# A change to a kernel

A Trainium2 kernel in raw Bass. Each change is traced through the code before it is run; then its result is given, and at the end why.

## The inputs

The reference program's inputs, by name, type and shape:

~~~text
x: float32 [128, 64, 256]
cond_256: float32 [128, 64]
L0_cond_weight: float32 [256]
L0_cond_bias: float32 [256]
L0_cond_lin_w: float32 [256, 64]
L0_cond_lin_b: float32 [256]
L1_cond_attn_gamma_w: float32 [256, 64]
L1_cond_attn_beta_w: float32 [256, 64]
L1_cond_W_q: float32 [256, 256]
L1_cond_W_k: float32 [256, 256]
L1_cond_W_v: float32 [256, 256]
L1_cond_W_o: float32 [256, 256]
L1_cond_attn_alpha_w: float32 [256, 64]
L1_cond_ffn_gamma_w: float32 [256, 64]
L1_cond_ffn_beta_w: float32 [256, 64]
L1_cond_gate_w: float32 [1024, 256]
L1_cond_hidden_w: float32 [1024, 256]
L1_cond_out_w: float32 [256, 1024]
L1_cond_out_b: float32 [256]
L1_cond_ffn_alpha_w: float32 [256, 64]
~~~

## The kernel

This version passes the check below. Parts that the changes do not touch are left out, as marked.

~~~python
from contextlib import ExitStack
import concourse.bass as bass
from concourse import mybir
ALU = mybir.AluOpType
ACT = mybir.ActivationFunctionType
F32 = mybir.dt.float32
F32R = mybir.dt.float32r
AX_X = mybir.AxisListType.X
P = 128
BATCH, SEQ, D = 128, 64, 256
HEADS, DH, HID, COND = 16, 16, 1024, 64
TOKENS = BATCH * SEQ
KT = D // P
HT = HID // P
BLK = 512
TILES = BLK // P
NBLK = TOKENS // BLK
PART = BLK // 2
PSEQ = PART // SEQ
NPART = 2 * NBLK
HALF = P // 2
NC = 4
VW = 2 * DH
SCALE = (HEADS / D) ** 0.5
LN_EPS, RMS_EPS = 1e-5, 1e-6
SHIFT, A_GAMMA, A_BETA, A_ALPHA, F_GAMMA, F_BETA, F_ALPHA = range(7)
WQ, WK, WV, WO = range(4)
LN_W, LN_B, LIN_B, OUT_B = range(4)
RES = 5
FFN_AT = 12
FIRST_SLOT = -8
FFN_STEPS = 4 * NPART
LAST_SLOT = FFN_AT + FFN_STEPS + 2
WCHUNK = 12
SPLITS = {-4: (0, 1), -3: (2,), -2: (3,), 0: (4,), 1: (5,), 2: (6,), 3: (7,), 4: (8,), 5: (9,), 6: (10,), 7: (11,)}
OUT_W_AT = -1
QUAD = 32
def conditioned_block(nc, x, cond_t, mod_w, feat_vecs, attn_w, gate_w, hidden_w, out_w, identity, head_mask, out_t):
    with ExitStack() as ctx:
        def sb(name, shape, dt=F32):
            return ctx.enter_context(nc.sbuf_tensor(name, shape, dt))
        def sem(name):
            return ctx.enter_context(nc.semaphore(name))
        psum = ctx.enter_context(nc.psum_tensor("psum", [P, 8, BLK], F32))
        bank = [psum[:, i] for i in range(8)]
        gate_bank, hidden_bank, y_bank = bank[0], bank[1], bank[2]
        turn_bank, norm_bank, work = bank[0], bank[1], bank[7]
        score_bank = bank[3:7]
        scores = psum[:, 3:7, 0:2 * SEQ].rearrange("p r (a k) -> p r a k", k=SEQ)
        attended_t = psum[:, 3:7, 2 * SEQ:4 * SEQ].rearrange("p s (h t) -> p h s t", h=2)
        mod = sb("mod", [P, 7, KT, BATCH])
        vecs = sb("vecs", [P, 4, KT])
        w_sq = sb("w_sq", [P, KT])
        ident = sb("ident", [P, P])
        mean_col = sb("mean_col", [P, 1])
        minus_half = sb("minus_half", [P, TILES])
        mask = sb("mask", [P, 4])
        pair = sb("pair", [P, 2])
        shift_vec = sb("shift_vec", [P, KT])
        scaled_bias = sb("scaled_bias", [P, KT])
        w_hi = sb("w_hi", [P, 4, KT, D], F32R)
        w_lo = sb("w_lo", [P, 4, KT, D], F32R)
# ... lines 63 to 75 left out
        xn_lo = sb("xn_lo", [P, KT, PART], F32R)
        q_heads = sb("q_heads", [P, 2, KT, PSEQ, SEQ])
        w_raw = sb("w_raw", [P, 4 * KT * D])
        k_heads = sb("k_heads", [P, 2, KT, PSEQ, 2 * SEQ])
        v_diag = sb("v_diag", [P, 2, PSEQ, 2 * NC, VW])
        least = [sb(f"least{i}", [P, 8]) for i in range(2)]
        row_sum = [sb(f"row_sum{i}", [P, 8]) for i in range(2)]
        inv_sum = [sb(f"inv_sum{i}", [P, 8]) for i in range(2)]
        probs = [sb(f"probs{i}", [P, 8 * SEQ]) for i in range(2)]
        probsT = [sb(f"probsT{i}", [P, NC * P]) for i in range(2)]
        att_hi = sb("att_hi", [P, 2, PART], F32R)
        att_lo = sb("att_lo", [P, 2, PART], F32R)
# ... lines 88 to 100 left out
        mod_stage = k_heads[0:COND].rearrange("p a b c d -> p (a b c d)")
        cond_sb = probs[0]
        loaded, mod_loaded, attn_loaded = sem("loaded"), sem("mod_loaded"), sem("attn_loaded")
        half_loaded, rest_loaded = sem("half_loaded"), sem("rest_loaded")
# ... lines 105 to 117 left out
        k_mm, k_out, q_mm, q_out, v_mm, v_out = (sem("k_mm"), sem("k_out"), sem("q_mm"), sem("q_out"),
                                                 sem("v_mm"), sem("v_out"))
        scored, least_made = sem("scored"), sem("least_made")
        scores_read, exp_made = sem("scores_read"), sem("exp_made")
        sum_made, inv_sum_made, probs_made = sem("sum_made"), sem("inv_sum_made"), sem("probs_made")
        probs_turned, probsT_out, attended = sem("probs_turned"), sem("probsT_out"), sem("attended")
        att_hi_made, att_lo_made, wo_mm = sem("att_hi_made"), sem("att_lo_made"), sem("wo_mm")
# ... lines 125 to 131 left out
        def is_part(m):
            return 0 <= m < NPART
        def is_seq(g):
            return 0 <= g < BATCH
        def is_step(f):
            return 0 <= f < FFN_STEPS
        def wide(g):
            return g < FFN_AT and g % 2 == 0
        def is_group(grp):
            return is_part(grp + 2) or is_part(grp - 2)
        def norm_step(s):
            return 3 if s == -2 else 2 if s == -1 else s % PSEQ
        def norm_cols(grp, n):
            return slice(0 if is_part(grp + 2) else 2 * n, 4 * n if is_part(grp - 2) else 2 * n)
        def part_mod(row, m):
            return mod[:, row, :, m * PSEQ:(m + 1) * PSEQ].unsqueeze(3).broadcast_to([P, KT, PSEQ, SEQ])
        def kt_mod(row, kt, m):
            return mod[:, row, kt, m * PSEQ:(m + 1) * PSEQ].unsqueeze(2).broadcast_to([P, PSEQ, SEQ])
        def by_seq(ap):
            return ap.rearrange("p (s t) -> p s t", t=SEQ)
        def kt_by_seq(ap):
            return ap.rearrange("p k (s t) -> p k s t", t=SEQ)
        def res_part(m):
            return x_res[:, m // 2 % RES, :, m % 2 * PART:(m % 2 + 1) * PART]
        def proj_bank(w, m):
            return y_bank if m == 0 and w in (WQ, WV) else work
        def by_kt(ap):
            return ap.rearrange("p (k c) -> p k c", k=KT)
        def mod_bank(i, width):
            return bank[(0, 2, 3, 4)[i // 4]][:, i % 4 * P:i % 4 * P + width]
        def split_cols(w, i):
            return w[:, i].rearrange("p k d -> p (k d)")
        def raw_weight(i):
            return w_raw[:, i * KT * D:(i + 1) * KT * D]
        def ffn_cols(w, c):
            return w[:].rearrange("p w c -> p (w c)")[:, c * BLK:(c + 1) * BLK]
        def raw_cols(c):
            return ffn_raw[c // 4 % 2][:, c % 4 * BLK:(c % 4 + 1) * BLK]
        @block.sync
        def _(sp):
            def load_x(b):
                sp.dma_start(xin[b % 2][:], x[b * BLK:(b + 1) * BLK, :].rearrange("(t p) d -> p t d", p=P)
                             ).then_inc(x_loaded[b % 2], 16)
            def load_half(i):
                sp.dma_start(xin[0][:, 2 * i:2 * i + 2], x[i * PART:(i + 1) * PART, :].rearrange("(t p) d -> p t d", p=P)
                             ).then_inc(half_loaded if i == 0 else x_loaded[0], 16)
            def load_mod(first, last, signal):
                sp.dma_start(mod_stage[:, first * D:last * D].rearrange("p (w d) -> p w d", d=D),
                             mod_w[first:last].rearrange("w c d -> c w d")).then_inc(signal, 16)
            def store(m):
                sp.wait_ge(y_made, m + 1)
                sp.dma_start(out_t.rearrange("(k p) c -> p k c", p=P)[:, :, m * PART:(m + 1) * PART], res_part(m)
                             ).then_inc(stored[m // 2 % RES], 16)
            sp.dma_start(cond_sb[0:COND, 0:BATCH], cond_t).then_inc(mod_loaded, 16)
            load_mod(SHIFT, A_BETA, mod_loaded)
            load_half(0)
            sp.dma_start(ident[:], identity).then_inc(loaded, 16)
            sp.dma_start(vecs[:], feat_vecs).then_inc(loaded, 16)
            sp.dma_start(mask[:], head_mask).then_inc(loaded, 16)
# ... lines 191 to 212 left out
        def _(pe):
            def three_pass(out, stat_hi, stat_lo, mov_hi, mov_lo, first, last):
                pe.matmul(out, stat_hi, mov_hi, start=first, stop=False)
                pe.matmul(out, stat_hi, mov_lo, start=False, stop=False)
                return pe.matmul(out, stat_lo, mov_hi, start=False, stop=last)
            def modulation(first, rows):
                for i in range(first * KT, (first + rows) * KT):
                    row, kt = i // KT, i % KT
                    mm = pe.matmul(mod_bank(i, P), mod_stage[:, row * D + kt * P:row * D + (kt + 1) * P],
                                   cond_sb[0:COND, 0:BATCH], start=True, stop=True)
                mm.then_inc(mod_mm, 1)
            def norm_bank_read(j, grp):
                if j == 0 and is_part(grp + 2):
                    pe.wait_ge(res_made, 2 * (grp + 2) + 2)
                if j == 1 and is_group(grp):
                    pe.wait_ge(ms_out, grp + 3)
                if j == 2 and is_part(grp + 2):
                    pe.wait_ge(scaled_a, grp + 3)
                if j == 2 and is_part(grp - 2):
                    pe.wait_ge(scaled_f, grp - 1)
            def norm_bank_free(s):
                norm_bank_read(norm_step(s - 1), (s - 1) // PSEQ)
                if s - FFN_AT >= 1:
                    pe.wait_ge(prod_made, min(s - FFN_AT, FFN_STEPS))
            def turn_x(m):
                pe.wait_ge(x_normed, m + 1)
                for i in range(2):
                    for kt in range(KT):
                        mm = pe.transpose(norm_bank[:, kt * PART + i * P:kt * PART + (i + 1) * P],
                                          xin[m // 2 % 2][:, m % 2 * 2 + i, kt * P:(kt + 1) * P], ident[:])
                mm.then_inc(x_turned, 1)
            def mean_squares(grp):
                if is_part(grp + 2):
                    pe.wait_ge(sq_sum_a, grp + 3)
                    for i in range(2):
                        mm = pe.matmul(norm_bank[:, i:i + 1], square_sum_a[:, i * P:(i + 1) * P], mean_col[:],
                                       start=True, stop=True)
                if is_part(grp - 2):
                    pe.wait_ge(sq_sum_f, grp - 1)
                    for i in range(2):
                        mm = pe.matmul(norm_bank[:, 2 + i:3 + i], square_sum_f[:, i * P:(i + 1) * P], mean_col[:],
                                       start=True, stop=True)
                mm.then_inc(ms_mm, 1)
            def spread_inverses(grp):
                pe.wait_ge(inv_made, grp + 3)
                cols = norm_cols(grp, 1)
                for i in range(cols.start, cols.stop):
                    mm = pe.transpose(norm_bank[:, i * P:(i + 1) * P], mean_sq[:, i:i + 1].broadcast_to([P, P]),
                                      ident[:])
                mm.then_inc(inv_spread, 1)
            def project(w, m):
                out = proj_bank(w, m)
                for mt in range(KT):
                    for kt in range(KT):
                        mm = three_pass(out[:, mt * PART:(mt + 1) * PART], w_hi[:, w, kt, mt * P:(mt + 1) * P],
                                        w_lo[:, w, kt, mt * P:(mt + 1) * P], xn_hi[:, kt], xn_lo[:, kt],
                                        kt == 0, kt == KT - 1)
                return mm
            def keys(m):
                if m == 0:
# ... lines 273 to 281 left out
            def queries(m):
                if m >= 1:
                    pe.wait_ge(k_out, m + 1)
                project(WQ, m).then_inc(q_mm, 1)
            def values(m):
                pe.wait_ge(q_out, m + 1)
                for t in range(2):
                    tok = slice(t * P, (t + 1) * P)
                    for kt in range(KT):
                        mm = three_pass(proj_bank(WV, m)[:, t * D:(t + 1) * D], xn_hi[:, kt, tok], xn_lo[:, kt, tok],
                                        w_hi[:, WV, kt], w_lo[:, WV, kt], kt == 0, kt == KT - 1)
                mm.then_inc(v_mm, 1)
            def attention_out(m):
                pe.wait_ge(att_lo_made, m + 1)
                pe.wait_ge(v_out, min(m + 3, NPART))
                if m + 3 > NPART:
                    pe.wait_ge(gated_a_made, m)
                for mt in range(KT):
                    for hh in range(2):
                        mm = three_pass(work[:, mt * PART:(mt + 1) * PART], w_hi[:, WO, hh, mt * P:(mt + 1) * P],
                                        w_lo[:, WO, hh, mt * P:(mt + 1) * P], att_hi[:, hh], att_lo[:, hh],
                                        hh == 0, hh == 1)
                mm.then_inc(wo_mm, 1)
            def score_banks_free(s):
                if is_seq(s - 1):
                    pe.wait_ge(scores_read, s)
                if s % PSEQ == 3 and is_part(s // PSEQ - 1):
                    pe.wait_ge(att_lo_made, s // PSEQ)
            def score(g):
                m, j = g // PSEQ, g % PSEQ
                if j == 0:
                    pe.wait_ge(q_out, m + 1)
                if g == 0:
                    pe.wait_ge(mod_out, 4)
                for kt in range(KT):
                    for r in range(4):
                        rows = slice(r * QUAD, (r + 1) * QUAD)
                        mm = pe.matmul(score_bank[r][kt * SEQ:(kt + 1) * SEQ, 0:2 * SEQ], q_heads[rows, m % 2, kt, j],
                                       k_heads[rows, m % 2, kt, j], start=True, stop=True)
                mm.then_inc(scored, 1)
            def turn_probs(g):
                pe.wait_ge(probs_made, g + 1)
                if g >= 1:
                    pe.wait_ge(probsT_out, g)
                if g + 2 - FFN_AT >= 1:
                    pe.wait_ge(act_made, g + 2 - FFN_AT)
                for r in range(4):
                    mm = pe.transpose(turn_bank[:, r * P:(r + 1) * P], probs[g % 2][:, r * P:(r + 1) * P], ident[:])
                mm.then_inc(probs_turned, 1)
            def times_values(g):
                m, j = g // PSEQ, g % PSEQ
                if j == 0:
                    pe.wait_ge(v_out, m + 1)
                pe.wait_ge(probsT_out, g + 1)
                for hh in range(2):
                    for c in range(NC):
                        at = (2 * hh + c % 2) * P + c // 2 * SEQ
                        mm = pe.matmul(score_bank[j][c * VW:(c + 1) * VW, (2 + hh) * SEQ:(3 + hh) * SEQ],
                                       v_diag[:, m % 2, j, 2 * c + hh], probsT[g % 2][:, at:at + SEQ],
                                       start=True, stop=True)
                mm.then_inc(attended, 1)
            def up(out, which, t, m):
                for kt in range(KT):
                    cols = slice(kt * HID + t * P, kt * HID + (t + 1) * P)
                    mm = three_pass(out, ffn_hi[:, which, cols], ffn_lo[:, which, cols], xf_hi[m % 2][:, kt],
                                    xf_lo[m % 2][:, kt], kt == 0, kt == KT - 1)
                return mm
            def gate(f):
                m, q = f // PSEQ, f % PSEQ
                if f == 0:
                    pe.wait_ge(ffn_lo_made, WCHUNK)
                if q == 0:
                    pe.wait_ge(lo_f, m + 1)
                if f >= 1:
                    pe.wait_ge(act_made, f)
                if is_seq(f + FFN_AT - 2):
                    pe.wait_ge(probsT_out, f + FFN_AT - 1)
                for u in range(2):
                    mm = up(gate_bank[:, u * PART:(u + 1) * PART], 0, 2 * q + u, m)
                mm.then_inc(gate_mm, 1)
            def hidden(f):
                m, q = f // PSEQ, f % PSEQ
                if f >= 1:
                    pe.wait_ge(prod_made, f)
                norm_bank_read(norm_step(f + FFN_AT), (f + FFN_AT) // PSEQ)
                for u in range(2):
                    mm = up(hidden_bank[:, u * PART:(u + 1) * PART], 1, 2 * q + u, m)
                mm.then_inc(hidden_mm, 1)
            def down(f):
                m, q = f // PSEQ, f % PSEQ
# ... lines 372 to 376 left out
                for mt in range(KT):
                    for u in range(2):
# ... lines 379 to 382 left out
                        if q == 0 and mt == 0 and u == 0:
                            pe.matmul(by_kt(y_bank), ffn_hi[:, 2, cols],
                                      prod_hi[f % 2][:].rearrange("p (b c) -> p b c", b=3)[:, 0:3:2],
                                      start=True, stop=False)
                        else:
                            pe.matmul(out, ffn_hi[:, 2, cols], hi, start=False, stop=False)
                        pe.matmul(out, ffn_hi[:, 2, cols], prod_lo[f % 2][:, tok], start=False, stop=False)
                        mm = pe.matmul(out, ffn_lo[:, 2, cols], hi, start=False,
                                       stop=q == 3 and mt == KT - 1 and u == 1)
                mm.then_inc(out_mm, 1)
            pe.wait_ge(mod_loaded, 16 * 2)
            modulation(SHIFT, 2)
            pe.wait_ge(loaded, 16 * 3)
            pe.wait_ge(consts_set, 1)
            for s in range(FIRST_SLOT, LAST_SLOT):
                grp, j, f = s // PSEQ, s % PSEQ, s - FFN_AT
                if is_seq(s - 2):
                    turn_probs(s - 2)
                score_banks_free(s)
                if is_seq(s - 3):
                    times_values(s - 3)
                if is_seq(s):
                    score(s)
                norm_bank_free(s)
                if j == 0 and is_part(grp + 2):
                    turn_x(grp + 2)
                if norm_step(s) == 1 and is_group(grp) and s >= 0:
                    mean_squares(grp)
                if norm_step(s) == 2 and is_group(grp) and s >= -4:
                    spread_inverses(grp)
                if s == FIRST_SLOT + 1:
                    mean_squares(grp)
                if s == FIRST_SLOT + 2:
                    spread_inverses(grp)
                if s == FIRST_SLOT + 1:
                    pe.wait_ge(rest_loaded, 16)
                    modulation(A_BETA, 2)
                if s == FIRST_SLOT + 2:
                    modulation(F_GAMMA, 3)
                if s == 0:
                    values(0)
                if j == 0 and is_part(grp + 1):
                    keys(grp + 1)
                if j == 1 and is_part(grp + 1):
                    queries(grp + 1)
                if s == FIRST_SLOT + 5:
                    mean_squares(grp)
                if j == 2 and 1 <= grp + 1 < NPART:
                    values(grp + 1)
                if j == 3 and is_part(grp - 1):
                    attention_out(grp - 1)
                if is_step(f):
                    gate(f)
                    hidden(f)
                if is_step(f - 1):
                    down(f - 1)
        @block.vector
        def _(dve):
            def token_stats(b, t):
                if t == 0:
                    dve.wait_ge(x_loaded[b % 2], 16 * (b // 2 + 1))
                    if b >= 1:
                        dve.wait_ge(var_made, b + 1)
                op = dve.bn_stats(stats[:, t], xin[b % 2][:, t])
                if t == TILES - 1:
                    op.then_inc(stats_made, 1)
# ... lines 449 to 463 left out
            def half_stats(i):
                dve.wait_ge(half_loaded if i == 0 else x_loaded[0], 16)
                for t in (2 * i, 2 * i + 1):
                    op = dve.bn_stats(stats[:, t], xin[0][:, t])
                op.then_inc(stats_made, 1)
                merge_stats(0, i + 1, slice(2 * i, 2 * i + 2))
            def normalise_half(b, i, no):
                dve.wait_ge(rstd_made, no)
                for t in (2 * i, 2 * i + 1):
                    op = dve.tensor_scalar(xin[b][:, t], xin[b][:, t], mean[b][:, t:t + 1], rstd[b][:, t:t + 1],
                                           ALU.subtract, ALU.mult)
                op.then_inc(x_normed, 1)
            def make_residual(m):
                b = m // 2
                if m == 0:
                    dve.wait_ge(shift_made, 3)
                if b == 3:
                    dve.wait_ge(ffn_lo_made, WCHUNK)
                if m % 2 == 0 and b >= RES:
                    dve.wait_ge(stored[b % RES], 16 * 2 * (b // RES))
                dve.wait_ge(x_turned, m + 1)
                for kt in range(KT):
                    dve.scalar_tensor_tensor(out=by_seq(res_part(m)[:, kt]), in0=by_seq(norm_bank[:, kt * PART:(kt + 1) * PART]),
                                             scalar=w_sq[:, kt:kt + 1], in1=kt_mod(SHIFT, kt, m),
                                             op0=ALU.mult, op1=ALU.add).then_inc(res_made, 1)
            def find_least(g):
                dve.wait_ge(scored, g + 1)
                if g >= 2:
                    dve.wait_ge(scores_read, g - 1)
                dve.tensor_reduce(least[g % 2][:].rearrange("p (r a) -> p r a", r=4), scores, AX_X, ALU.min
                                  ).then_inc(least_made, 1)
            def centre(g):
                dve.wait_ge(least_made, g + 1)
                if g >= 2:
                    dve.wait_ge(probs_turned, g - 1)
                dve.tensor_tensor(probs[g % 2][:].rearrange("p (r a k) -> p r a k", r=4, k=SEQ), scores,
                                  least[g % 2][:].rearrange("p (r a) -> p r a", r=4).unsqueeze(3)
                                  .broadcast_to([P, 4, 2, SEQ]), ALU.subtract).then_inc(scores_read, 1)
            def invert_sums(g):
                if wide(g):
                    dve.wait_ge(exp_made, sum(wide(i) for i in range(g + 1)))
                else:
                    dve.wait_ge(scores_read, g + 1)
                dve.tensor_reduce(row_sum[g % 2][:], probs[g % 2][:].rearrange("p (h k) -> p h k", k=SEQ), AX_X,
                                  ALU.add).then_inc(sum_made, 1)
                dve.wait_ge(sum_made, g + 1)
                if g >= 2:
                    dve.wait_ge(probs_made, g - 1)
                dve.reciprocal(inv_sum[g % 2][:], row_sum[g % 2][:]).then_inc(inv_sum_made, 1)
            def attended_lo(m):
                dve.wait_ge(att_hi_made, m + 1)
                dve.tensor_tensor(kt_by_seq(att_lo[:]), attended_t, kt_by_seq(att_hi[:].bitcast(F32)), ALU.subtract
                                  ).then_inc(att_lo_made, 1)
            def gate_attention(m):
                if m == 0:
                    dve.wait_ge(mod_out, 4)
                dve.wait_ge(wo_mm, m + 1)
                if m >= 1:
                    dve.wait_ge(resid_made, m)
                dve.tensor_tensor(kt_by_seq(gated_a[:]), kt_by_seq(by_kt(work)), part_mod(A_ALPHA, m), ALU.mult
                                  ).then_inc(gated_a_made, 1)
            def mean_squares_out(grp):
                dve.wait_ge(ms_mm, grp + 3)
                if grp >= -1:
                    dve.wait_ge(inv_spread, grp + 2)
                cols = norm_cols(grp, 1)
                dve.tensor_scalar(mean_sq[:, cols], norm_bank[:, cols], RMS_EPS, None, ALU.add).then_inc(ms_out, 1)
            def scale_by_rms(normed, first):
                return dve.tensor_tensor(normed[:], normed[:],
                                         norm_bank[:, first:first + PART].unsqueeze(1).broadcast_to([P, KT, PART]),
                                         ALU.mult)
            def scale_a(m):
                dve.wait_ge(inv_spread, m + 1)
                dve.wait_ge(gamma_a, m + 1)
                scale_by_rms(normed_a, 0).then_inc(scaled_a, 1)
            def scale_f(m):
                dve.wait_ge(inv_spread, m + 5)
                dve.wait_ge(gamma_f, m + 1)
                scale_by_rms(normed_f, PART).then_inc(scaled_f, 1)
            def ffn_split_lo(m):
                dve.wait_ge(hi_f, m + 1)
                dve.tensor_tensor(xf_lo[m % 2][:], normed_f[:], xf_hi[m % 2][:].bitcast(F32), ALU.subtract
                                  ).then_inc(lo_f, 1)
            def activate(f):
                dve.wait_ge(tanh_made, f + 1)
                if f >= 1:
                    dve.wait_ge(prod_made, f)
                dve.scalar_tensor_tensor(out=act_gate, in0=tanh[:], scalar=1.0, in1=gate_bank,
                                         op0=ALU.add, op1=ALU.mult).then_inc(act_made, 1)
            def product(f):
                dve.wait_ge(act_made, f + 1)
                dve.wait_ge(hidden_mm, f + 1)
                if f >= 1:
                    dve.wait_ge(prod_lo_made, f)
                dve.tensor_tensor(prod, hidden_bank, act_gate, ALU.mult).then_inc(prod_made, 1)
            def product_lo(f):
                dve.wait_ge(prod_hi_made, f + 1)
                if f >= 2:
                    dve.wait_ge(out_mm, f - 1)
                dve.tensor_tensor(prod_lo[f % 2][:], prod, prod_hi[f % 2][:, 0:BLK].bitcast(F32), ALU.subtract
                                  ).then_inc(prod_lo_made, 1)
# ... lines 565 to 574 left out
            def split_ffn_weights(c):
                dve.wait_ge(ffn_hi_made, c + 1)
                dve.scalar_tensor_tensor(out=ffn_cols(ffn_lo, c), in0=raw_cols(c), scalar=1.0 if c < 8 else 0.5,
                                         in1=ffn_cols(ffn_hi, c).bitcast(F32), op0=ALU.mult, op1=ALU.subtract
                                         ).then_inc(ffn_lo_made, 1)
            def split_attention_weights(w):
                dve.wait_ge(w_hi_made, w + 1)
                dve.tensor_tensor(split_cols(w_lo, w), raw_weight(w), split_cols(w_hi, w).bitcast(F32), ALU.subtract
                                  ).then_inc(w_lo_made, 1)
# ... lines 584 to 590 left out
            normalise_half(0, 0, 1)
            dve.wait_ge(shift_made, 2)
            dve.wait_ge(mod_out, 1)
            for kt in range(KT):
                op = dve.tensor_scalar(mod[:, SHIFT, kt], mod[:, SHIFT, kt], vecs[:, LN_W, kt:kt + 1],
                                       shift_vec[:, kt:kt + 1], ALU.mult, ALU.add)
            op.then_inc(shift_made, 1)
            half_stats(1)
            for s in range(FIRST_SLOT, LAST_SLOT):
                grp, j, f = s // PSEQ, s % PSEQ, s - FFN_AT
                if is_step(f - 1):
                    product_lo(f - 1)
                if is_seq(s):
                    find_least(s)
                    if wide(s):
                        centre(s)
                if j == 0 and is_part(grp + 2):
                    make_residual(grp + 2)
                if j == 1 and is_group(grp):
                    mean_squares_out(grp)
                if norm_step(s) == 2 and is_part(grp + 2):
                    scale_a(grp + 2)
                if j == 2 and is_part(grp - 1):
                    attended_lo(grp - 1)
                if j == 2 and is_part(grp - 2):
                    scale_f(grp - 2)
                if j == 1 and is_part(grp - 4):
                    gate_ffn(grp - 4)
# ... lines 619 to 636 left out
                if is_step(f):
                    activate(f)
                if is_seq(s):
                    invert_sums(s)
                if is_step(f):
# ... lines 642 to 649 left out
        def _(act):
            def square_a(m):
                act.wait_ge(res_made, 2 * m + 2)
                if m >= 1:
                    act.wait_ge(sq_sum_a, m)
                act.activation(squares_a[:], res_part(m), ACT.Square).then_inc(squared_a, 1)
            def square_f(m):
                act.wait_ge(resid_made, m + 1)
                if m >= 1:
                    act.wait_ge(sq_sum_f, m)
                act.activation(squares_f[:], res_part(m), ACT.Square).then_inc(squared_f, 1)
            def split_hi_a(m):
                act.wait_ge(xn_a, m + 1)
                if m >= 1:
                    act.wait_ge(v_mm, m)
                act.activation(xn_hi[:], normed_a[:], ACT.Copy).then_inc(hi_a, 1)
            def split_hi_f(m):
                act.wait_ge(xn_f, m + 1)
                if m >= 2:
                    act.wait_ge(hidden_mm, PSEQ * (m - 1))
                act.activation(xf_hi[m % 2][:], normed_f[:], ACT.Copy).then_inc(hi_f, 1)
            def keys_out(m):
                act.wait_ge(k_mm, m + 1)
                if m >= 2:
                    act.wait_ge(scored, PSEQ * (m - 1))
                for a in range(2):
                    op = act.activation(k_heads[:, m % 2, :, :, a * SEQ:(a + 1) * SEQ], kt_by_seq(by_kt(work)),
                                        ACT.Copy, scale=pair[:, a:a + 1])
                op.then_inc(k_out, 1)
            def queries_out(m):
                act.wait_ge(q_mm, m + 1)
                if m >= 2:
                    act.wait_ge(scored, PSEQ * (m - 1))
                act.activation(q_heads[:, m % 2].rearrange("p k s t -> p (k s t)"), proj_bank(WQ, m), ACT.Copy, scale=-SCALE
                               ).then_inc(q_out, 1)
            def values_out(m):
# ... lines 686 to 688 left out
                for s in range(2):
                    for ho in range(2):
                        src = proj_bank(WV, m)[s * HALF:(s + 1) * HALF].rearrange("p (t c w) -> p t c w", t=2, w=VW)
                        dst = v_diag[ho * HALF:(ho + 1) * HALF, m % 2].rearrange("p (t s) c w -> p t s c w", s=2)
                        op = act.activation(dst[:, :, s, :, ho * DH:(ho + 1) * DH],
                                            src[:, :, :, ho * DH:(ho + 1) * DH], ACT.Copy)
                op.then_inc(v_out, 1)
            def exponentials(g):
                if wide(g):
                    act.wait_ge(scores_read, g + 1)
                    act.activation(probs[g % 2][:], probs[g % 2][:], ACT.Exp, scale=-1.0).then_inc(exp_made, 1)
                    return
                act.wait_ge(least_made, g + 1)
                if g % PSEQ == 2 and is_part(g // PSEQ - 1):
                    act.wait_ge(att_lo_made, g // PSEQ)
                if g >= 2:
                    act.wait_ge(probs_turned, g - 1)
                for h in range(8):
                    op = act.activation(probs[g % 2][:, h * SEQ:(h + 1) * SEQ], scores[:, h // 2, h % 2], ACT.Exp,
                                        bias=least[g % 2][:, h:h + 1], scale=-1.0)
                op.then_inc(scores_read, 1)
            def probs_out(g):
                act.wait_ge(probs_turned, g + 1)
                if g >= 2:
                    act.wait_ge(attended, g - 1)
                act.activation(probsT[g % 2][:], turn_bank, ACT.Copy).then_inc(probsT_out, 1)
            def attended_hi(m):
                g = PSEQ * (m + 1) + 2
                act.wait_ge(attended, PSEQ * (m + 1))
                if is_seq(g):
                    act.wait_ge(scores_read if wide(g) else least_made, g + 1)
                if m >= 1:
                    act.wait_ge(wo_mm, m)
                act.activation(kt_by_seq(att_hi[:]), attended_t, ACT.Copy).then_inc(att_hi_made, 1)
            def half_tanh(f):
                act.wait_ge(gate_mm, f + 1)
                if f >= 1:
                    act.wait_ge(act_made, f)
                act.activation(tanh[:], gate_bank, ACT.Tanh, scale=0.5).then_inc(tanh_made, 1)
            def product_hi(f):
                act.wait_ge(prod_made, f + 1)
                if f >= 2:
                    act.wait_ge(out_mm, f - 1)
                act.activation(prod_hi[f % 2][:, 0:BLK], prod, ACT.Copy).then_inc(prod_hi_made, 1)
            def split_ffn_weights(c):
                if c % 8 == 0:
                    act.wait_ge(ffn_loaded, 32 + 2 * c)
                act.activation(ffn_cols(ffn_hi, c), raw_cols(c), ACT.Copy,
                               scale=1.0 if c < 8 else 0.5).then_inc(ffn_hi_made, 1)
            def mod_rows(rows, first):
                width = (rows.stop - rows.start) * KT * P
                act.activation(mod[:, rows].rearrange("p w k s -> p (w k s)"), mod_bank(first, width), ACT.Copy
                               ).then_inc(mod_out, 1)
            def split_attention_weights():
                act.wait_ge(attn_loaded, 16)
                for w in (WQ, WK, WV, WO):
                    act.activation(split_cols(w_hi, w), raw_weight(w), ACT.Copy).then_inc(w_hi_made, 1)
            act.wait_ge(consts_set, 1)
            act.activation(probsT[0][:, 0:1], mean_col[:], ACT.Tanh)
            act.wait_ge(loaded, 16 * 3)
            act.wait_ge(mod_mm, 1)
            for kt in range(KT):
                op = act.activation(mod[:, SHIFT, kt], mod_bank(kt, P), ACT.Tanh, bias=vecs[:, LIN_B, kt:kt + 1])
            op.then_inc(mod_out, 1)
            mod_rows(slice(A_GAMMA, A_GAMMA + 1), 2)
            act.wait_ge(v_cleared, 1)
            act.activation(prod_hi[0][:, BLK:], v_diag[:].rearrange("p a s c w -> p (a s c w)")[:, 0:PART], ACT.Copy
                           ).then_inc(zeros_made, 1)
            act.wait_ge(pairs_made, 1)
            for s in range(FIRST_SLOT, LAST_SLOT):
                grp, j, f = s // PSEQ, s % PSEQ, s - FFN_AT
                if is_seq(s - 2):
                    probs_out(s - 2)
                if s == 0:
                    split_hi_a(1)
                if j == 0 and is_part(grp - 2):
                    square_f(grp - 2)
                if j == 0 and is_part(grp + 2):
                    square_a(grp + 2)
                if s == FIRST_SLOT:
                    split_attention_weights()
                    act.wait_ge(mod_mm, 2)
                    mod_rows(slice(A_BETA, A_ALPHA + 1), 4)
                if j == 2 and is_part(grp - 1):
                    attended_hi(grp - 1)
                if j == 3 and is_part(grp + 2) and s != -1:
                    split_hi_a(grp + 2)
                if j == 3 and is_part(grp - 2):
                    split_hi_f(grp - 2)
                if s == FIRST_SLOT + 3:
                    act.wait_ge(mod_mm, 3)
                    act.activation(mod[:, F_GAMMA:F_BETA + 1].rearrange("p w k s -> p (w k s)"),
                                   mod_bank(8, 4 * P), ACT.Copy)
                    mod_rows(slice(F_ALPHA, F_ALPHA + 1), 12)
                if is_seq(s):
                    exponentials(s)
                if is_step(f):
# ... lines 786 to 803 left out
        def _(pool):
            def token_rstd(b):
                pool.wait_ge(var_made, b + 2)
                pool.tensor_tensor(rstd[b % 2][:], rstd[b % 2][:], minus_half[:], ALU.pow).then_inc(rstd_made, 1)
            def half_rstd(i):
                tiles = slice(2 * i, 2 * i + 2)
                pool.wait_ge(var_made, i + 1)
                pool.tensor_tensor(rstd[0][:, tiles], rstd[0][:, tiles], minus_half[:, tiles], ALU.pow
                                   ).then_inc(rstd_made, 1)
            def inverse_rms(grp):
                pool.wait_ge(ms_out, grp + 3)
                cols = norm_cols(grp, 1)
                pool.tensor_tensor(mean_sq[:, cols], mean_sq[:, cols], minus_half[:, cols], ALU.pow
                                   ).then_inc(inv_made, 1)
            def sum_squares_a(m):
                pool.wait_ge(squared_a, m + 1)
                if m >= 1:
                    pool.wait_ge(ms_mm, m)
                pool.tensor_tensor(square_sum_a[:], squares_a[:, 0], squares_a[:, 1], ALU.add).then_inc(sq_sum_a, 1)
            def sum_squares_f(m):
                pool.wait_ge(squared_f, m + 1)
                if m >= 1:
                    pool.wait_ge(ms_mm, m + 4)
                pool.tensor_tensor(square_sum_f[:], squares_f[:, 0], squares_f[:, 1], ALU.add).then_inc(sq_sum_f, 1)
# ... lines 828 to 835 left out
            def apply_beta_a(m):
                if m == 0:
                    pool.wait_ge(mod_out, 3)
                pool.wait_ge(scaled_a, m + 1)
                pool.tensor_tensor(kt_by_seq(normed_a[:]), kt_by_seq(normed_a[:]), part_mod(A_BETA, m), ALU.add
                                   ).then_inc(xn_a, 1)
            def split_lo_a(m):
                pool.wait_ge(hi_a, m + 1)
                pool.tensor_tensor(xn_lo[:], normed_a[:], xn_hi[:].bitcast(F32), ALU.subtract).then_inc(lo_a, 1)
# ... lines 845 to 852 left out
            def apply_beta_f(m):
                pool.wait_ge(scaled_f, m + 1)
                pool.tensor_tensor(kt_by_seq(normed_f[:]), kt_by_seq(normed_f[:]), part_mod(F_BETA, m), ALU.add
                                   ).then_inc(xn_f, 1)
            def normalise_tokens(b, t):
                if t == 0:
                    pool.wait_ge(rstd_made, b + 2)
                op = pool.tensor_scalar(xin[b % 2][:, t], xin[b % 2][:, t], mean[b % 2][:, t:t + 1],
                                        rstd[b % 2][:, t:t + 1], ALU.subtract, ALU.mult)
                if t % 2 == 1:
                    op.then_inc(x_normed, 1)
            def normalise_probs(g):
                pool.wait_ge(inv_sum_made, g + 1)
                by_head = probs[g % 2][:].rearrange("p (h k) -> p h k", k=SEQ)
                pool.tensor_tensor(by_head, by_head, inv_sum[g % 2][:].unsqueeze(2).broadcast_to([P, 8, SEQ]), ALU.mult
                                   ).then_inc(probs_made, 1)
            def add_attention(m):
                pool.wait_ge(gated_a_made, m + 1)
                pool.tensor_tensor(res_part(m), res_part(m), gated_a[:], ALU.add).then_inc(resid_made, 1)
            def add_ffn(m):
                pool.wait_ge(gated_f_made, m + 1)
                pool.tensor_tensor(res_part(m), res_part(m), gated_f, ALU.add).then_inc(y_made, 1)
            pool.memset(mean_col[:], 1.0 / D)
            pool.memset(minus_half[:], -0.5).then_inc(consts_set, 1)
            pool.memset(v_diag[:], 0.0).then_inc(v_cleared, 1)
            pool.wait_ge(consts_set, 1)
            half_rstd(0)
            for s in range(FIRST_SLOT, LAST_SLOT):
                grp, j, f = s // PSEQ, s % PSEQ, s - FFN_AT
                if is_seq(s - 1):
                    normalise_probs(s - 1)
                if s == 0:
                    split_lo_a(1)
                if j == 0 and is_part(grp - 2):
                    sum_squares_f(grp - 2)
                if j == 0 and is_part(grp + 2):
                    sum_squares_a(grp + 2)
                    if s == FIRST_SLOT:
                        half_rstd(1)
                    apply_gamma_a(grp + 2)
                if j == 0 and is_part(grp - 2):
                    apply_gamma_f(grp - 2)
                if j == 1 and is_group(grp):
                    inverse_rms(grp)
                if j == 2 and is_part(grp - 2):
                    apply_beta_f(grp - 2)
                if norm_step(s) == 2 and is_part(grp + 2):
                    apply_beta_a(grp + 2)
                if j == 3 and is_part(grp + 2) and s != -1:
                    split_lo_a(grp + 2)
                if j == 0 and grp % 2 == 1 and 1 <= (grp + 3) // 2 < NBLK:
                    token_rstd((grp + 3) // 2)
                if grp % 2 == 1 and 2 <= (grp + 3) // 2 < NBLK:
                    normalise_tokens((grp + 3) // 2, j)
                if j == 3 and is_part(grp - 1):
                    add_attention(grp - 1)
                if j == 1 and is_part(grp - 4):
                    add_ffn(grp - 4)
def kernel(**inputs):
    import numpy as np
    import concourse.bacc as bacc
    from concourse import mybir as mb
    from concourse.bass_utils import run_bass_kernel_spmd
    a = {k: np.asarray(v) for k, v in inputs.items()}
    f = {k[len("L1_cond_"):]: v for k, v in a.items() if k.startswith("L1_cond_")}
    by_partition = lambda v: v.reshape(KT, P).T
    split_heads = lambda w: w.reshape(2, 2, 2, 2, DH, D)
    wv = split_heads(f["W_v"]).transpose(0, 2, 1, 3, 4, 5).reshape(D, D)
    wo = split_heads(f["W_o"].T).transpose(1, 0, 2, 3, 4, 5).reshape(D, D)
    mod_rows = [a["L0_cond_lin_w"], f["attn_gamma_w"], f["attn_beta_w"], f["attn_alpha_w"],
                f["ffn_gamma_w"], f["ffn_beta_w"], f["ffn_alpha_w"]]
    features = np.arange(P)
    arrays = {
        "x": a["x"].reshape(TOKENS, D),
        "cond_t": a["cond_256"].T,
        "mod_w": np.stack([w.T for w in mod_rows]),
        "feat_vecs": np.stack([by_partition(v) for v in
                               (a["L0_cond_weight"], a["L0_cond_bias"], a["L0_cond_lin_b"], f["out_b"])], axis=1),
        "attn_w": np.stack([f["W_q"].T, f["W_k"].T, wv.T, wo]),
        "gate_w": f["gate_w"].T,
        "hidden_w": f["hidden_w"].T,
        "out_w": f["out_w"].T,
        "identity": np.eye(P, dtype=np.float32),
        "head_mask": (features[:, None] % HALF // DH == np.arange(4)[None, :]).astype(np.float32),
    }
    nc = bacc.Bacc("TRN2", target_bir_lowering=False, num_devices=1)
    args, feeds = [], {}
    for name, v in arrays.items():
        v = np.ascontiguousarray(v)
        feeds[f"{name}_dram"] = v
        args.append(nc.dram_tensor(f"{name}_dram", v.shape, mb.dt.from_np(v.dtype), kind="ExternalInput").ap())
    args.append(nc.dram_tensor("out_t_dram", (D, TOKENS), F32, kind="ExternalOutput").ap())
    conditioned_block(nc, *args)
    r = run_bass_kernel_spmd(nc, [feeds], core_ids=[0])
    got = r.results[0]["out_t_dram"]
    return np.ascontiguousarray(got.T).reshape(BATCH, SEQ, D)
~~~

## The check

Each version is built for the chip and then run in the instruction-level simulator with its race detector on. The run must end, and the outputs must be finite and agree with the reference within bounds. A version can fail by a data race, a semaphore race, a deadlock, NaN or inf, wrong values, a read of memory that it has not written, or a refusal by the build. The simulator fills memory that was never written with NaN and refuses most reads of bytes that still belong to an earlier tile.

## Change 1, to the kernel above

~~~diff
--- before.py
+++ after.py
@@ -46,8 +46,9 @@
         gate_bank, hidden_bank, y_bank = bank[0], bank[1], bank[2]
         turn_bank, norm_bank, work = bank[0], bank[1], bank[7]
         score_bank = bank[3:7]
-        scores = psum[:, 3:7, 0:2 * SEQ].rearrange("p r (a k) -> p r a k", k=SEQ)
-        attended_t = psum[:, 3:7, 2 * SEQ:4 * SEQ].rearrange("p s (h t) -> p h s t", h=2)
+        scores = [psum[:, 3:7, i * P:(i + 1) * P].rearrange("p r (a k) -> p r a k", k=SEQ) for i in range(2)]
+        attended_t = psum[:, 3:7, 2 * P:3 * P].rearrange("p s (h t) -> p h s t", h=2)
+        odd_turned = psum[:, 3:7, 3 * P:4 * P]
         mod = sb("mod", [P, 7, KT, BATCH])
         vecs = sb("vecs", [P, 4, KT])
         w_sq = sb("w_sq", [P, KT])
@@ -305,8 +306,10 @@
             def score_banks_free(s):
                 if is_seq(s - 1):
                     pe.wait_ge(scores_read, s)
-                if s % PSEQ == 3 and is_part(s // PSEQ - 1):
-                    pe.wait_ge(att_lo_made, s // PSEQ)
+                if is_seq(s - 3):
+                    pe.wait_ge(probsT_out, s - 2)
+                if s % PSEQ == 0 and is_part(s // PSEQ - 2):
+                    pe.wait_ge(att_lo_made, s // PSEQ - 1)
             def score(g):
                 m, j = g // PSEQ, g % PSEQ
                 if j == 0:
@@ -316,17 +319,16 @@
                 for kt in range(KT):
                     for r in range(4):
                         rows = slice(r * QUAD, (r + 1) * QUAD)
-                        mm = pe.matmul(score_bank[r][kt * SEQ:(kt + 1) * SEQ, 0:2 * SEQ], q_heads[rows, m % 2, kt, j],
+                        mm = pe.matmul(score_bank[r][kt * SEQ:(kt + 1) * SEQ, g % 2 * P:(g % 2 + 1) * P], q_heads[rows, m % 2, kt, j],
                                        k_heads[rows, m % 2, kt, j], start=True, stop=True)
                 mm.then_inc(scored, 1)
             def turn_probs(g):
                 pe.wait_ge(probs_made, g + 1)
-                if g >= 1:
-                    pe.wait_ge(probsT_out, g)
-                if g + 2 - FFN_AT >= 1:
+                if g % 2 == 0 and g + 2 - FFN_AT >= 1:
                     pe.wait_ge(act_made, g + 2 - FFN_AT)
                 for r in range(4):
-                    mm = pe.transpose(turn_bank[:, r * P:(r + 1) * P], probs[g % 2][:, r * P:(r + 1) * P], ident[:])
+                    out = turn_bank[:, r * P:(r + 1) * P] if g % 2 == 0 else odd_turned[:, r]
+                    mm = pe.transpose(out, probs[g % 2][:, r * P:(r + 1) * P], ident[:])
                 mm.then_inc(probs_turned, 1)
             def times_values(g):
                 m, j = g // PSEQ, g % PSEQ
@@ -336,7 +338,7 @@
                 for hh in range(2):
                     for c in range(NC):
                         at = (2 * hh + c % 2) * P + c // 2 * SEQ
-                        mm = pe.matmul(score_bank[j][c * VW:(c + 1) * VW, (2 + hh) * SEQ:(3 + hh) * SEQ],
+                        mm = pe.matmul(score_bank[j][c * VW:(c + 1) * VW, (4 + hh) * SEQ:(5 + hh) * SEQ],
                                        v_diag[:, m % 2, j, 2 * c + hh], probsT[g % 2][:, at:at + SEQ],
                                        start=True, stop=True)
                 mm.then_inc(attended, 1)
@@ -354,7 +356,7 @@
                     pe.wait_ge(lo_f, m + 1)
                 if f >= 1:
                     pe.wait_ge(act_made, f)
-                if is_seq(f + FFN_AT - 2):
+                if f % 2 == 0 and is_seq(f + FFN_AT - 2):
                     pe.wait_ge(probsT_out, f + FFN_AT - 1)
                 for u in range(2):
                     mm = up(gate_bank[:, u * PART:(u + 1) * PART], 0, 2 * q + u, m)
@@ -396,18 +398,22 @@
             pe.wait_ge(consts_set, 1)
             for s in range(FIRST_SLOT, LAST_SLOT):
                 grp, j, f = s // PSEQ, s % PSEQ, s - FFN_AT
-                if is_seq(s - 2):
-                    turn_probs(s - 2)
-                score_banks_free(s)
-                if is_seq(s - 3):
-                    times_values(s - 3)
-                if is_seq(s):
-                    score(s)
-                norm_bank_free(s)
+                if s % 2 == 0:
+                    if is_seq(s - 2):
+                        turn_probs(s - 2)
+                    score_banks_free(s)
+                    if is_seq(s - 1):
+                        turn_probs(s - 1)
+                    for g in (s - 4, s - 3):
+                        if is_seq(g):
+                            times_values(g)
+                    for g in (s, s + 1):
+                        if is_seq(g):
+                            score(g)
+                if norm_step(s) != 1 or s < 0:
+                    norm_bank_free(s)
                 if j == 0 and is_part(grp + 2):
                     turn_x(grp + 2)
-                if norm_step(s) == 1 and is_group(grp) and s >= 0:
-                    mean_squares(grp)
                 if norm_step(s) == 2 and is_group(grp) and s >= -4:
                     spread_inverses(grp)
                 if s == FIRST_SLOT + 1:
@@ -431,6 +437,9 @@
                     values(grp + 1)
                 if j == 3 and is_part(grp - 1):
                     attention_out(grp - 1)
+                if norm_step(s) == 1 and is_group(grp) and s >= 0:
+                    norm_bank_free(s)
+                    mean_squares(grp)
                 if is_step(f):
                     gate(f)
                     hidden(f)
@@ -487,16 +496,16 @@
                                              scalar=w_sq[:, kt:kt + 1], in1=kt_mod(SHIFT, kt, m),
                                              op0=ALU.mult, op1=ALU.add).then_inc(res_made, 1)
             def find_least(g):
-                dve.wait_ge(scored, g + 1)
+                dve.wait_ge(scored, g + 2 - g % 2)
                 if g >= 2:
                     dve.wait_ge(scores_read, g - 1)
-                dve.tensor_reduce(least[g % 2][:].rearrange("p (r a) -> p r a", r=4), scores, AX_X, ALU.min
+                dve.tensor_reduce(least[g % 2][:].rearrange("p (r a) -> p r a", r=4), scores[g % 2], AX_X, ALU.min
                                   ).then_inc(least_made, 1)
             def centre(g):
                 dve.wait_ge(least_made, g + 1)
                 if g >= 2:
                     dve.wait_ge(probs_turned, g - 1)
-                dve.tensor_tensor(probs[g % 2][:].rearrange("p (r a k) -> p r a k", r=4, k=SEQ), scores,
+                dve.tensor_tensor(probs[g % 2][:].rearrange("p (r a k) -> p r a k", r=4, k=SEQ), scores[g % 2],
                                   least[g % 2][:].rearrange("p (r a) -> p r a", r=4).unsqueeze(3)
                                   .broadcast_to([P, 4, 2, SEQ]), ALU.subtract).then_inc(scores_read, 1)
             def invert_sums(g):
@@ -600,10 +609,12 @@
                 grp, j, f = s // PSEQ, s % PSEQ, s - FFN_AT
                 if is_step(f - 1):
                     product_lo(f - 1)
-                if is_seq(s):
-                    find_least(s)
-                    if wide(s):
-                        centre(s)
+                if s % 2 == 0:
+                    for g in (s, s + 1):
+                        if is_seq(g):
+                            find_least(g)
+                            if wide(g):
+                                centre(g)
                 if j == 0 and is_part(grp + 2):
                     make_residual(grp + 2)
                 if j == 1 and is_group(grp):
@@ -699,24 +710,31 @@
                     act.activation(probs[g % 2][:], probs[g % 2][:], ACT.Exp, scale=-1.0).then_inc(exp_made, 1)
                     return
                 act.wait_ge(least_made, g + 1)
-                if g % PSEQ == 2 and is_part(g // PSEQ - 1):
+                if g % PSEQ >= 2 and is_part(g // PSEQ - 1):
                     act.wait_ge(att_lo_made, g // PSEQ)
                 if g >= 2:
                     act.wait_ge(probs_turned, g - 1)
                 for h in range(8):
-                    op = act.activation(probs[g % 2][:, h * SEQ:(h + 1) * SEQ], scores[:, h // 2, h % 2], ACT.Exp,
+                    op = act.activation(probs[g % 2][:, h * SEQ:(h + 1) * SEQ], scores[g % 2][:, h // 2, h % 2], ACT.Exp,
                                         bias=least[g % 2][:, h:h + 1], scale=-1.0)
                 op.then_inc(scores_read, 1)
+            def score_minima_found(g):
+                if is_seq(g + 1):
+                    act.wait_ge(least_made, g + 2)
+                    if wide(g) or wide(g + 1):
+                        act.wait_ge(scores_read, g + 1 + wide(g + 1))
             def probs_out(g):
                 act.wait_ge(probs_turned, g + 1)
                 if g >= 2:
                     act.wait_ge(attended, g - 1)
-                act.activation(probsT[g % 2][:], turn_bank, ACT.Copy).then_inc(probsT_out, 1)
+                if g % 2 == 1:
+                    score_minima_found(g + 1)
+                act.activation(probsT[g % 2][:].rearrange("p (r c) -> p r c", r=4),
+                               odd_turned if g % 2 == 1 else turn_bank.rearrange("p (r c) -> p r c", r=4), ACT.Copy
+                               ).then_inc(probsT_out, 1)
             def attended_hi(m):
-                g = PSEQ * (m + 1) + 2
                 act.wait_ge(attended, PSEQ * (m + 1))
-                if is_seq(g):
-                    act.wait_ge(scores_read if wide(g) else least_made, g + 1)
+                score_minima_found(PSEQ * (m + 1) + 2)
                 if m >= 1:
                     act.wait_ge(wo_mm, m)
                 act.activation(kt_by_seq(att_hi[:]), attended_t, ACT.Copy).then_inc(att_hi_made, 1)
@@ -757,7 +775,7 @@
             act.wait_ge(pairs_made, 1)
             for s in range(FIRST_SLOT, LAST_SLOT):
                 grp, j, f = s // PSEQ, s % PSEQ, s - FFN_AT
-                if is_seq(s - 2):
+                if s % 2 == 0 and is_seq(s - 2):
                     probs_out(s - 2)
                 if s == 0:
                     split_hi_a(1)
@@ -769,6 +787,8 @@
                     split_attention_weights()
                     act.wait_ge(mod_mm, 2)
                     mod_rows(slice(A_BETA, A_ALPHA + 1), 4)
+                if s % 2 == 0 and is_seq(s - 1):
+                    probs_out(s - 1)
                 if j == 2 and is_part(grp - 1):
                     attended_hi(grp - 1)
                 if j == 3 and is_part(grp + 2) and s != -1:
@@ -879,7 +899,7 @@
             half_rstd(0)
             for s in range(FIRST_SLOT, LAST_SLOT):
                 grp, j, f = s // PSEQ, s % PSEQ, s - FFN_AT
-                if is_seq(s - 1):
+                if s % 2 == 1 and is_seq(s - 1):
                     normalise_probs(s - 1)
                 if s == 0:
                     split_lo_a(1)
@@ -908,6 +928,8 @@
                     add_attention(grp - 1)
                 if j == 1 and is_part(grp - 4):
                     add_ffn(grp - 4)
+                if s % 2 == 1 and is_seq(s):
+                    normalise_probs(s)
 def kernel(**inputs):
     import numpy as np
     import concourse.bacc as bacc
~~~

### Trace

1. The hunks in order:
   - Views: `scores` becomes two views, columns 0:128 and 128:256 of banks 3-6. `attended_t` moves to 256:384, and `odd_turned` takes 384:512.
   - `score_banks_free`: gains a `probsT_out` wait. The `att_lo_made` wait moves to s%4==0.
   - `score`: the output column now depends on g%2.
   - `turn_probs`: loses the `probsT_out` wait, and odd g writes `odd_turned`.
   - `times_values`: writes columns (4+hh)*64.
   - `gate`: waits for `probsT_out` only on even f.
   - PE loop: attention work runs in pairs on even slots.
   - PE loop: `mean_squares` moves behind projections, with its `norm_bank_free`.
   - `find_least` and `centre`: use views by parity and run in pairs.
   - ACT: `exponentials` gets a wider wait, `score_minima_found` is new, `probs_out` runs in pairs, `attended_hi` uses the new helper.
   - Pool: odd `normalise_probs` moves to the end of the odd slot.

2. Shapes and legality. A bank has 512 fp32 columns; 0:128, 128:256, 256:384 and 384:512 are disjoint. `times_values` writes 256:320 and 320:384, which `attended_t` splits as h=0,1. `odd_turned[:, r]` is [128,128] inside bank 3+r. `probs_out` copies [128,4,128] to [128,4,128], a ScalarE PSUM read and SBUF write. `start=True` clears the written bits of whole banks, but every group in banks 3-6 is one matmul or transpose, so nothing later accumulates.

3. The bank rule. The Trainium skill's PSUM page says two engines in one bank and quadrant collide even on disjoint columns, reads against reads included. So every PE, ACT and DVE access of banks 3-6 must be ordered. PE in even slot s runs: `turn_probs(s-2)` (bank 0), the free waits, `turn_probs(s-1)`, `times_values(s-4)`, `times_values(s-3)`, `score(s)`, `score(s+1)`.

4. Do the free waits cover all earlier readers? `scores_read >= s` means `exponentials(s-1)` is done; it waited `least_made >= s`, so `find_least(s-1)` and, before it on DVE, `centre(s-2)` are done. `probsT_out >= s-2` covers `probs_out(s-3)`, the last `odd_turned` reader. `attended_lo` runs in j==2 slots. The next PE trip is s%4==0, with `att_lo_made >= s//PSEQ - 1`: at s=8 it waits 1, and part 0 was read in slot 6. At s=6 the preceding slot pair (4,5) has no attended reader. At s=2 only `scores_read >= 2` applies, and nothing has used `odd_turned` yet. Covered for all three trips.

5. ACT's `probs_out(s-1)` against later PE writes in slot s. `probs_turned >= s` alone would let it start while `times_values(s-4)` writes. `score_minima_found(s)` waits `least_made >= s+2`; `find_least` waits `scored` s+2, after the last PE write of the slot. DVE's `centre(s)` precedes `find_least(s+1)` anyway. At the end, s=128, `is_seq(129)` fails and no least wait exists. There `attended >= 126` holds only after `times_values(125)`, PE's last write in that slot. PE's next one, slot 130, waits `probsT_out >= 128`. Closed by those two lines.

6. Does `exponentials(s)` read while `find_least(s+1)` reads? For s>=12 its own wait is only s+1. ACT has already passed `probs_out(s-1)`, which waited for s+2. For s=0 there is no such copy, but g=0 is wide and reads SBUF; g=1 waits `least_made >= 2`. Against `attended_lo`, g%4 of 2 or 3 waits `att_lo_made >= g//PSEQ`: g=15 waits 3, part 2, read in DVE slot 14. Slots with j 0 and 1 have no `attended_lo`. `attended_hi(m)` waits the same minima, and `attended_lo` waits `att_hi_made`.

7. Bank 0 after the removed wait. `turn_probs(s-2)` overwrites what `probs_out(s-4)` reads. Is that copy known complete? PE waits `probs_made >= s-1`; Pool waits `inv_sum_made`; DVE waits `exp_made` or `scores_read` from `exponentials(s-2)`. On ACT, slot s-2 issues `probs_out(s-4)` before that exponential. The PSUM page calls ScalarE's queue strict FIFO and has engine-attached increments fire on completion, so the later increment carries the earlier copy. At s=14 the wide/narrow switch changes which semaphore, not the chain. Against the gate, `act_made >= s-12` covers both readers. An odd gate follows an even one that waited `probsT_out >= s-2` in the slot before, and no new bank-0 turn comes between.

8. `scores_read` has two incrementing engines. For s=10: `centre(10)` makes 11, `find_least(11)` follows on DVE, and ACT's `exponentials(11)` waits `least_made >= 12` before making 12. For s=8, the next centre, g=10, needs `scored >= 12`, which needs PE's `scores_read >= 10`. Increments therefore alternate in one order. From g=12 ACT alone increments. No ambiguous wait remains.

9. SBUF reuse. `centre(s)` waits `probs_turned >= s-1`; `exponentials(s+1)` waits s. `least[(s+1)%2]` waits `scores_read >= s`. `probsT[0]` at `probs_out(s-2)` waits `attended >= s-3`, i.e. `times_values(s-4)`; `probs_out(s-1)` waits s-2. `inv_sum` waits `probs_made >= g-1`.

10. Deadlock search. ACT slot s opens with `probs_out(s-2)`, waiting for `times_values(s-4)`, which PE issues after `turn_probs(s-1)`. Does that turn need ACT slot s? It needs `probs_made >= s`: Pool at the end of slot s-1, DVE `invert_sums(s-1)`, ACT `exponentials(s-1)`, whose `least_made >= s` came in DVE slot s-2. All are earlier. `times_values(s-3)` needs `probsT_out >= s-2`, made in ACT slot s-2. DVE's `find_least(s+1)` needs PE slot s only. `square_a` in j==0 sits before `probs_out(s-1)` and needs `make_residual`, DVE slot s after `find_least`, and `turn_x`, PE slot s after `score`; neither needs `probs_out(s-1)`. `gate` on even f needs only `probs_out(s-2)`. Pool's moved call is in the same relative position as before. No cycle.

11. Moved `mean_squares`. At j==1 PE now runs `queries(grp+1)` first, waiting `k_out`. The printed ACT work before it in this slot, `exponentials`, needs no `ms_mm`; the position of `keys_out` calls is in lines left out, but `gate` already followed `queries`, so `k_out` cannot rest on this slot's gate. `norm_bank_free(s)` still precedes the write, with `res_made` and `prod_made`. At grp 34, s=137, `is_group` fails and the free call vanishes; `hidden` itself waits `prod_made >= f`, and no norm work remains.

12. Left-out parts: `values_out`'s wait is not printed. `times_values(s-3)` still completes part grp-1 in slot j==2, as before; even sequences are now one slot later but within the part's last slot. `down`, `gate_ffn`, `keys` and `merge_stats` do not show the deciding lines of this change.

13. Weighing. No fault was met. The riskiest new access is the ACT read of `odd_turned` in banks shared with scores and values; `act.wait_ge(least_made, g + 2)` in `score_minima_found`, with `pe.wait_ge(probsT_out, s - 2)`, closes it. The removed bank-0 wait rests on the ACT queue order. The forecast is a pass.

Verdict before the run: it passes the check (chance of passing: 86 in 100).

### Result

The version passed the check.

## Why change 1 passed

A near version failed with a data race:

~~~text
PsumBankConflict: PSUM bank conflict (core 0): Activation READ(psum) and the earlier DVE READ(psum) both use PSUM bank 3, partitions 0-31, and nothing orders them: the earlier instruction is DVE instruction #109 and engine Activation is only synchronized with DVE instructions through #108.
Prior Instruction I-11224 : DVE TensorTensor wait:S[att_hi_made]>=1 out=[dt.float32r@att_lo_set:[[512, 128], [1, 512]]] in=[dt.float32@psum_set+1792:[[4096, 128], [64, 2], [512, 4], [1, 64]], dt.float32@att_hi_set:[[512, 128], [1, 512]]] op=AluOpType.subtract  update:S[att_lo_made]++1
[cut]
~~~

From that version to this one:

~~~diff
--- before.py
+++ after.py
@@ -711,5 +711,5 @@
                     return
                 act.wait_ge(least_made, g + 1)
-                if g % PSEQ == 2 and is_part(g // PSEQ - 1):
+                if g % PSEQ >= 2 and is_part(g // PSEQ - 1):
                     act.wait_ge(att_lo_made, g // PSEQ)
                 if g >= 2:
~~~

The riskiest place is `exponentials(7)` against `attended_lo(0)`. Pairing moves `find_least(7)` into DVE slot 6, ahead of `attended_lo(0)` in that slot. `act.wait_ge(least_made, g + 1)` with g = 7 therefore no longer covers that DVE read of banks 3-6. In the old kernel `find_least(7)` came in slot 7, after `attended_lo(0)`, so the same wait did cover it.

`exponentials(6)` is wide, reads SBUF and returns before any `att_lo_made` wait, so it protects nothing for g = 7. The line that holds is `if g % PSEQ >= 2 and is_part(g // PSEQ - 1):` with `act.wait_ge(att_lo_made, g // PSEQ)`, here 1.

The near version had `g % PSEQ == 2`. Its message names the DVE TensorTensor with `wait:S[att_hi_made]>=1` and `update:S[att_lo_made]++1`, which is `attended_lo(0)`. The Activation reader is cut off; it is likely `exponentials(7)`. From g = 14 the narrow even call already makes the wait before its odd partner.

The deciding rule is that two engines may not read one bank and quadrant at once, even at disjoint columns. The PSUM page states it and the message enforces it. The other handovers of the attention work in banks 3-6 are closed by `score_banks_free` and `score_minima_found`, together with the readers' own waits on `scored`, `least_made`, `attended` and `att_hi_made`.

On a chip. No chip run of this version is shown, and a pass in the simulator leaves that open.

The trace in hindsight. The forecast was right. Step 6 decided it: it asks whether `exponentials` can meet `attended_lo` and closes it with the `att_lo_made` wait for "g%4 of 2 or 3". Its example, g = 15, recounts correctly (value 3, part 2, DVE slot 14), yet there `exponentials(14)` has already waited for 3. The cases that need the widened test are g = 7 and g = 11, which the step did not work through.

Step 7 rests on ACT queue order, and the pass settles for the checker its doubt about the removed bank-0 wait. The pass also settles the deadlock search of step 10. Steps 11 and 12 touch left-out lines, the `keys_out` calls and the wait in `values_out`, and say so.

To carry over. When a producer is moved ahead of another reader on its engine, recheck every wait that used its semaphore to cover that reader too. Test the trips where a branch, such as `wide(g)`, returns before the guarding wait.
